# A change to a kernel

A Trainium2 kernel in raw Bass. Each change is traced through the code before it is run; then its result is given, and at the end why.

## The inputs

From the reference program:

~~~python
kernel_name = 'mk_prb_d2_jaxref_r8_9d6a14'
~~~

The reference program's inputs, by name, type and shape:

~~~text
L0_attn_x: float32 [32, 256, 128]
L0_attn_rby: float32 [3]
L0_attn_Wq: float32 [128, 128]
L0_attn_bq: float32 [128]
L0_attn_Wk: float32 [128, 128]
L0_attn_bk: float32 [128]
L0_attn_Wv: float32 [128, 128]
L0_attn_bv: float32 [128]
L0_attn_Wo: float32 [128, 128]
L0_attn_bo: float32 [128]
L0_attn_ln_gamma: float32 [128]
L0_attn_ln_beta: float32 [128]
L0_ffn_Wg: float32 [128, 8]
L0_ffn_W1: float32 [8, 128, 256]
L0_ffn_W2: float32 [8, 256, 128]
L1_attn_qkv_w: float32 [384, 128]
L1_attn_qkv_b: float32 [384]
L1_attn_proj_w: float32 [128, 128]
L1_attn_proj_b: float32 [128]
L1_attn_projection_matrix: float32 [64, 8]
L1_ffn_router_W: float32 [2, 128, 6]
L1_ffn_router_b: float32 [2, 6]
L1_ffn_gate_bias: float32 [2, 6]
L1_ffn_exp_Wup: float32 [6, 128, 128]
L1_ffn_exp_bup: float32 [6, 128]
L1_ffn_exp_Wg: float32 [6, 128, 128]
L1_ffn_exp_bg: float32 [6, 128]
L1_ffn_exp_Wdown: float32 [6, 128, 128]
L1_ffn_exp_bdown: float32 [6, 128]
L1_ffn_share_Wup: float32 [128, 256]
L1_ffn_share_bup: float32 [256]
L1_ffn_share_Wg: float32 [128, 128]
L1_ffn_share_bg: float32 [128]
L1_ffn_share_Wdown: float32 [128, 128]
L1_ffn_share_bdown: float32 [128]
L1_ffn_norm_w: float32 [2, 128]
~~~

## The kernel

This version passes the check below. Parts that the changes do not touch are left out, as marked.

~~~python
import math
from contextlib import ExitStack
import concourse.bass as bass
from concourse import mybir
F32 = mybir.dt.float32
F32R = mybir.dt.float32r
I32 = mybir.dt.int32
ALU = mybir.AluOpType
ACT = mybir.ActivationFunctionType
AX = mybir.AxisListType
P = 128
SEQ = 256
# ... lines 13 to 16 left out
HEADS, HD = 16, 8
# ... lines 18 to 21 left out
BASE = 32
# ... lines 23 to 54 left out
    def __init__(self, eng, sem, base=0):
        self.eng, self.sem, self.base, self.n = eng, sem, base, 0
# ... lines 57 to 66 left out
def carry_wait(core, eng):
    eng.sem_inc(core.passed, 1)
# ... lines 69 to 84 left out
def norm_block(nc, core, x_dram, pack_dram):
    with ExitStack() as ctx:
        sb = lambda name, shape, dt=F32: ctx.enter_context(nc.sbuf_tensor(name, shape, dt))
        sem = lambda name: based(nc, ctx, name)
# ... lines 89 to 108 left out
        def _(sp):
# ... lines 110 to 115 left out
            with sp.Fori(0, TILES // CHUNK // 2 - 1) as i:
                for par in range(2):
                    sp.wait_ge(x_in[par], 16 * i + 16 + BASE)
                    carry_wait(core, sp)
# ... lines 120 to 124 left out
        def _(pool):
            pool.memset(core.minus_half[:, :], -0.5).then_inc(half, 1)
            pool.wait_ge(half, 1 + BASE)
            def inverse_std(c):
                pool.wait_ge(mv_ready, CHUNK * c.n + CHUNK + BASE)
                pool.wait_ge(xn_ready, CHUNK * c.n - CHUNK + BASE)
                carry_wait(core, pool)
# ... lines 132 to 135 left out
                carry_wait(core, pool)
# ... lines 137 to 140 left out
        def _(dve):
            def moments(c):
# ... lines 143 to 147 left out
                carry_wait(core, dve)
# ... lines 149 to 161 left out
        def _(act):
            def move(c):
                act.wait_ge(logits_done, c.n - 1 + BASE)
                for g in range(HALVES):
                    act.wait_ge(turned, HALVES * c.n + g + 1 + BASE)
                    act.activation(xnt[:, c.par, g], ps_t[g][:, :], ACT.Copy).then_inc(xnt_ready, 1)
                    act.activation(core.xnt[:, bass.ds((c.n * HALVES + g) * (GROUP * P), GROUP * P)], ps_t[g][:, :],
                                   ACT.Copy).then_inc(moved, 1)
            def keep(c):
                act.wait_ge(logits_done, c.n + 1 + BASE)
                act.activation(core.probs[:, tiles_of(c), :], ps_l[c.par][:, 0:CHUNK * E0].rearrange("p (t e) -> p t e", e=E0),
                               ACT.Copy).then_inc(logits_kept, 1)
# ... lines 174 to 202 left out
        sem = lambda name: based(nc, ctx, name)
# ... lines 204 to 344 left out
def attention_block(nc, core):
    with ExitStack() as ctx:
        sb = lambda name, shape, dt=F32: ctx.enter_context(nc.sbuf_tensor(name, shape, dt))
        sem = lambda name: based(nc, ctx, name)
# ... lines 349 to 412 left out
        def _(pool):
# ... lines 414 to 438 left out
            def start(q):
                pool.wait_ge(projected, 8 * q.n - 8 + BASE)
                pool.wait_ge(v_made, 2 * q.n - 2 + BASE)
                carry_wait(core, pool)
                pool.tensor_tensor(xpt[:, q.par], core.xnt[:, bass.ds(q.n * SEQ, SEQ)], pe_t[:, :],
                                   ALU.add).then_inc(xpt_ready, 1)
            def upper_half(p, s):
                pool.wait_ge(full_ready, 8 * p.n + s + 1 + BASE)
                pool.wait_ge(split, 8 * p.n + s - 1 + BASE)
                carry_wait(core, pool)
                pool.tensor_copy(upper[:, s % 2], full[:, s % 2]).then_inc(upper_ready, 1)
            def residual(t):
                pool.wait_ge(y_ready, t.n + BASE)
                carry_wait(core, pool)
# ... lines 453 to 459 left out
            def inverse_std(t):
                pool.wait_ge(mv_ready, 2 * t.n + 2 + BASE)
                carry_wait(core, pool)
# ... lines 463 to 465 left out
            def finish(t):
# ... lines 467 to 471 left out
                carry_wait(core, pool)
# ... lines 473 to 488 left out
        def _(sp):
            sp.wait_ge(dve_set, 1 + BASE)
            with sp.Fori(0, BATCH // 2) as i:
                for par in range(2):
                    n = 2 * i + par
                    for pair in range(2):
                        two = slice(2 * pair, 2 * pair + 2)
                        sp.wait_ge(split, 8 * n + 2 * pair + 2 + BASE)
                        carry_wait(core, sp)
                        sp.wait_ge(scored, 8 * n - 12 + 4 * pair + BASE)
                        carry_wait(core, sp)
# ... lines 500 to 505 left out
        def _(dve):
# ... lines 507 to 560 left out
            def sum_y(b):
# ... lines 562 to 569 left out
                carry_wait(core, dve)
# ... lines 571 to 602 left out
        def _(act):
# ... lines 604 to 606 left out
            def biased(p, s, place):
# ... lines 608 to 610 left out
                act.activation(full[:, s % 2], ps_a[place % 2][:, 0:SEQ], ACT.Identity,
                               bias=(bk if isk else bq)[:, g:g + 1], scale=1.0 if isk else factor).then_inc(full_ready, 1)
# ... lines 613 to 616 left out
            def move_o(b, half):
                act.wait_ge(av_done, 8 * b.n + 4 * half + 4 + BASE)
                act.wait_ge(o_turned, 2 * b.n + BASE)
                act.activation(ot[:, 2 * half:2 * half + 2], ps_o[half][:, :].rearrange("p (g q) -> p g q", g=2),
                               ACT.Copy).then_inc(ot_ready, 1)
            def move_at(t):
                act.wait_ge(at_turned, t.n + 1 + BASE)
                act.activation(att[:, :, :].rearrange("p t d -> p (t d)"), ps_o[1][:, 0:256], ACT.Copy).then_inc(att_ready, 1)
# ... lines 625 to 749 left out
def expert_block(nc, core):
    with ExitStack() as ctx:
        sb = lambda name, shape, dt=F32: ctx.enter_context(nc.sbuf_tensor(name, shape, dt))
        sem = lambda name: based(nc, ctx, name)
        pb = lambda name, cols: ctx.enter_context(nc.psum_tensor(name, [P, cols], F32))
        N = GROUP * P
# ... lines 756 to 761 left out
        gate = sb("e_gate", [P, 2, GROUP, E0])
        ps_h = [pb(f"e_ps_h{u}", 512) for u in range(4)]
        ps_y = [pb(f"e_ps_y{u}", 512) for u in range(2)]
        gate_ready, h_made, h_ready, y_made = sem("e_gate_ready"), sem("e_h_made"), sem("e_h_ready"), sem("e_y_made")
# ... lines 766 to 774 left out
        def _(pool):
            with pool.Fori(0, ROUNDS) as i:
                for u in range(2):
# ... lines 778 to 780 left out
                    carry_wait(core, pool)
                    pool.tensor_copy(x_hi[:, u], group).then_inc(x_hi_ready, 1)
                    pool.wait_ge(x_hi_ready, n + 1 + BASE)
                    carry_wait(core, pool)
                    pool.tensor_tensor(x_lo[:, u], group, x_hi[:, u].bitcast(F32), ALU.subtract).then_inc(x_lo_ready, 1)
        @block.tensor
        def _(pe):
            def hidden(n, n_side, e):
                pe.wait_ge(x_lo_ready, n + 1 + BASE)
                for f in range(2):
                    pe.wait_ge(h_ready, (16 * n + 2 * e + f - 3 if e >= 2 else 16 * n) + BASE)
                    product(pe, ps_h[2 * (e % 2) + f][:, :], (w1_hi[:, e, f, :], w1_lo[:, e, f, :]),
                            (x_hi[:, n_side], x_lo[:, n_side])).then_inc(h_made, 1)
            def output(n, e):
                pe.wait_ge(h_ready, 16 * n + 2 * e + 2 + BASE)
# ... lines 796 to 811 left out
        def _(act):
            with act.Fori(0, ROUNDS) as i:
                for u in range(2):
                    n = 2 * i + u
                    for e in range(E0):
                        for f in range(2):
                            act.wait_ge(h_made, 16 * n + 2 * e + f + 1 + BASE)
                            act.wait_ge(y_made, (8 * n + e - 1 if e >= 2 else 8 * n) + BASE)
                            act.activation(hid[:, e % 2, f, :], ps_h[2 * (e % 2) + f][:, :], ACT.Gelu).then_inc(h_ready, 1)
        @block.vector
        def _(dve):
# ... lines 823 to 827 left out
            with dve.Fori(0, ROUNDS) as i:
                for u in range(2):
                    n = 2 * i + u
                    dve.tensor_copy(gate[:, u], core.gates[:, bass.ds(n * GROUP, GROUP), :]).then_inc(gate_ready, 1)
                    dve.wait_ge(gate_ready, n + 1 + BASE)
                    for e in range(E0):
                        dve.wait_ge(y_made, 8 * n + e + 1 + BASE)
                        for t in range(GROUP):
                            ps, out, g = ps_y[e % 2][:, t * P:(t + 1) * P], acc[:, u, t, :], gate[:, u, t, e:e + 1]
# ... lines 837 to 845 left out
def second_block(nc, core, out_dram):
    with ExitStack() as ctx:
        sb = lambda name, shape, dt=F32: ctx.enter_context(nc.sbuf_tensor(name, shape, dt))
        sem = lambda name: based(nc, ctx, name)
        pb = lambda name, cols: ctx.enter_context(nc.psum_tensor(name, [P, cols], F32))
        N = GROUP * P
# ... lines 852 to 854 left out
        EPS = 1e-6
# ... lines 856 to 861 left out
        x_hi = sb("s_x_hi", [P, 2, CYCLES, N], F32R)
# ... lines 863 to 865 left out
        gate_hi = sb("s_gate_hi", [P, STEPS, P], F32R)
        gate_lo = sb("s_gate_lo", [P, STEPS, P], F32R)
        gate_b = sb("s_gate_b", [P, STEPS])
        half_b = sb("s_half_b", [P, STEPS])
        h = sb("s_h", [P, 4, N])
        th = sb("s_th", [P, 2, N])
        h2 = sb("s_h2", [P, 2, N])
        acc = sb("s_acc", [P, 2, GROUP, P])
        down = sb("s_down", [P, STEPS - 1, P])
        msq = sb("s_msq", [P, GROUP])
        rms = sb("s_rms", [P, GROUP])
        sq = sb("s_sq", [P, P])
        g = sb("s_g", [P, GROUP, E1])
        gb = sb("s_gb", [P, GROUP, E1])
        eq = sb("s_eq", [P, GROUP, E1])
        first = sb("s_first", [P, GROUP, E1])
        second = sb("s_second", [P, GROUP, E1])
        top = sb("s_top", [P, GROUP])
        w = sb("s_w", [P, 2, GROUP, 8])
        wt = sb("s_wt", [8, N])
        wp_hi = sb("s_wp_hi", [P, 2, HEADS * M], F32R)
        wp_lo = sb("s_wp_lo", [P, 2, HEADS * M], F32R)
        bp = sb("s_bp", [2, 2, HEADS * M], F32R)
        bp_hi = sb("s_bp_hi", [2, HEADS * M], F32R)
        one_f = sb("s_one_f", [2, P])
        ones = sb("s_ones", [2, P], F32R)
        v = sb("s_v", [P, 2, 2, C, 32])
        fmax = sb("s_fmax", [P, 2, HEADS])
        feat = sb("s_feat", [P, 4, HEADS * M])
        qpt = sb("s_qpt", [P, C, 2, P])
        kvt = sb("s_kvt", [P, 2, P])
        kv = sb("s_kv", [P, C, 32])
        ot = sb("s_ot", [P, 2, 2, P])
        den = sb("s_den", [P, 2, HEADS])
        rec = sb("s_rec", [P, 2, HEADS])
        at = sb("s_at", [P, 2, P])
        att = sb("s_att", [P, 2, P])
        res = sb("s_res", [P, 2, GROUP, P])
        ps_c = pb("s_ps_c", 1024)
        ps_m = pb("s_ps_m", 512)
        ps_u = pb("s_ps_u", 512)
        ps_g = [pb(f"s_ps_g{u}", 512) for u in range(2)]
        ps_d = pb("s_ps_d", 512)
        ps_n = pb("s_ps_n", 512)
        set_pool, set_pe, set_dve, set_act = sem("s_set_pool"), sem("s_set_pe"), sem("s_set_dve"), sem("s_set_act")
        st_ready, mv_ready, ve_ready, rstd_ready = sem("s_st_ready"), sem("s_mv_ready"), sem("s_ve_ready"), sem("s_rstd_ready")
        xn_ready, cur_ready = sem("s_xn_ready"), sem("s_cur_ready")
# ... lines 913 to 919 stand in the diff
        o_own = sem("s_o_own")
        hi_ready, lo_ready = sem("s_hi_ready"), sem("s_lo_ready")
        res_ready, fin_done, written = sem("s_res_ready"), sem("s_fin_done"), sem("s_written")
        JOBS = ("TURN", "GATE", "V", "WT", "KVT", "KV", "OT", "O", "AT", "OUT")
        TURN, GATE, V, WT, KVT, KV, OT, O, AT, OUT = range(len(JOBS))
        made = [sem(f"s_made_{name}") for name in JOBS]
        read = [sem(f"s_read_{name}") for name in JOBS]
        nc.all_engine_barrier()
        block = ctx.enter_context(nc.Block())
        ident = field(core, "ident")
        GROUPS = TILES // GROUP
        TAIL = 5
        CJ = 6
        K0, Q0, K1, TQ0, Q1, TQ1 = range(CJ)
        FEATURES = [(K0, 0, 0), (Q0, 1, 0), (K1, 0, 1), (Q1, 1, 1)]
        tiles = lambda t: slice(t * P, (t + 1) * P)
        weights = lambda name: field(core, name).rearrange("p (e n) -> p e n", n=P)
        up_w, gw_w = weights("up"), weights("gw")
        def step(x):
            if x < NS:
                return (weights("s_up")[:, x, :], field(core, "s_up_b")[:, x:x + 1], field(core, "s_gw"),
                        field(core, "s_gw_b"), E1)
            e = x - NS
            return up_w[:, e, :], field(core, "up_b")[:, e:e + 1], gw_w[:, e, :], field(core, "gw_b")[:, e:e + 1], e
        class Run:
            def __init__(self, i, j):
                self.b, self.j = 4 * i + j, j
                self.side, self.cyc = j % 2, j // 2
                self.group = 2 * i + self.side
        def over_runs(eng, head, slot):
            def window(run, nxt, then):
                for k in range(TAIL, STEPS):
                    slot(k, None, run, nxt)
                for k in range(TAIL):
                    slot(k, run, nxt, then)
            start = Run(0, 0)
            head(start)
            for k in range(TAIL):
                slot(k, None, start, Run(0, 1))
            with eng.Fori(0, GROUPS // 2 - 1) as i:
                for j in range(4):
                    window(Run(i, j), *[Run(i, m) if m < 4 else Run(i + 1, m - 4) for m in (j + 1, j + 2)])
            end = GROUPS // 2 - 1
            for j in range(4):
                window(Run(end, j), *[Run(end, m) if m < 4 else None for m in (j + 1, j + 2)])
        def behind(k, lag, prev, run):
            return (run, k - lag) if k >= lag else (prev, k - lag + STEPS)
        @block.gpsimd
        def _(pool):
            c = Chain(pool, set_pool)
            c.step(pool.tensor_scalar(down[:, 0:E1, :], weights("down"), 0.5, None, ALU.mult))
            c.step(pool.tensor_scalar(down[:, E1, :], field(core, "s_down"), 0.5, None, ALU.mult))
            c.link(pool.memset(v[:, :, :, :, :], 0.0))
            c.step(pool.memset(v[:, :, :, :, HD:HD + 1], 1.0))
            c.step(pool.memset(v[:, :, :, :, 2 * HD + 1:2 * HD + 2], 1.0))
            c.link(pool.memset(w[:, :, :, :], 0.0))
            c.step(pool.memset(w[:, :, :, E1:E1 + 1], float(NS)))
            c.link(pool.memset(one_f[:, :], 1.0))
            c.link(pool.tensor_copy(ones[:, :], one_f[:, :]))
# ... lines 979 to 988 stand in the diff
                pool.tensor_scalar(ve[:, :], mv[:, :, 1], 1e-5, None, ALU.add).then_inc(ve_ready, 1)
                pool.wait_ge(ve_ready, r.group + 1 + BASE)
                pool.tensor_tensor(rstd[:, :], ve[:, :], core.minus_half[:, 0:GROUP], ALU.pow).then_inc(rstd_ready, 1)
            def halve(r):
                pool.wait_ge(read[TURN], r.b + 1 + BASE)
                carry_wait(core, pool)
                pool.tensor_copy(x_hi[:, r.side, r.cyc], curt[:, r.side, r.cyc]).then_inc(hi_ready, 1)
                pool.wait_ge(hi_ready, r.b + 1 + BASE)
                pool.tensor_tensor(x_lo[:, r.side, r.cyc], curt[:, r.side, r.cyc], x_hi[:, r.side, r.cyc].bitcast(F32),
                                   ALU.subtract).then_inc(lo_ready, 1)
            def head(r):
                inverse_std(r)
# ... lines 1001 to 1007 stand in the diff
                if k == 1 and nxt and nxt.cyc == 0:
                    inverse_std(nxt)
                if k == 2 and prev:
                    pool.wait_ge(msq_ready, 4 * prev.b + 4 + BASE)
                    carry_wait(core, pool)
                    pool.tensor_scalar(msq[:, :], msq[:, :], 1.0 / P, EPS, ALU.mult, ALU.add).then_inc(rms_own, 1)
                    pool.wait_ge(rms_own, prev.b + 1 + BASE)
                    pool.tensor_tensor(rms[:, :], msq[:, :], core.minus_half[:, 0:GROUP], ALU.pow).then_inc(rms_ready, 1)
                if k == 4 and prev and prev.cyc == 1:
                    pool.wait_ge(cur_ready, 4 * prev.b + 4 + BASE)
                    pool.wait_ge(read[OUT], prev.b + 1 + BASE)
                    pool.tensor_tensor(res[:, prev.side], res[:, prev.side], cur[:, prev.side, CYCLES],
                                       ALU.add).then_inc(fin_done, 1)
                if k == 7 and run.cyc == 0:
                    pool.wait_ge(written, 16 * run.group - 16 + BASE)
                    carry_wait(core, pool)
                    pool.tensor_tensor(res[:, run.side], core.x[:, bass.ds(run.group * GROUP, GROUP), :],
                                       field(core, "pb").unsqueeze(1).broadcast_to([P, GROUP, P]),
                                       ALU.add).then_inc(res_ready, 1)
            over_runs(pool, head, slot)
        @block.sync
        def _(sp):
            out = out_dram.rearrange("(t p) d -> p t d", p=P)
            with sp.Fori(0, GROUPS // 2) as i:
                for side in range(2):
                    sp.wait_ge(fin_done, 2 * i + side + 1 + BASE)
                    carry_wait(core, sp)
                    sp.dma_start(out[:, bass.ds((2 * i + side) * GROUP, GROUP), :], res[:, side]).then_inc(written, 16)
                    sp.wait_ge(written, 16 * (2 * i + side) + 16 + BASE)
                    carry_wait(core, sp)
            sp.wait_ge(written, 16 * GROUPS + BASE)
        @block.vector
        def _(dve):
            scale = 1.0 / math.sqrt(HD)
            c = Chain(dve, set_dve)
            for i in range(2):
                dve.wait_ge(set_pe, 2 * i + 1 + BASE)
                c.link(dve.tensor_scalar(wp_hi[:, i, :], ps_c[:, :], scale, None, ALU.mult))
                c.link(dve.scalar_tensor_tensor(wp_lo[:, i, :], ps_c[:, :], scale, wp_hi[:, i, :].bitcast(F32),
                                                ALU.mult, ALU.subtract))
                dve.wait_ge(set_pe, 2 * i + 2 + BASE)
                c.link(dve.tensor_scalar(bp_hi[:, :], ps_c[0:2, :], scale, None, ALU.mult))
                lo = qpt[0:2, :, :, :].rearrange("p a b c -> p (a b c)")[:, 0:HEADS * M]
                c.link(dve.tensor_scalar(lo, ps_c[0:2, :], scale, None, ALU.mult))
                c.link(dve.scalar_tensor_tensor(bp[:, i, :], bp_hi[:, :].bitcast(F32),
                                                field(core, "bias_lo")[0:2, :], lo, ALU.mult, ALU.add))
            dve.wait_ge(set_pe, 5 + BASE)
            c.link(dve.tensor_copy(feat[:, 0, :], ps_c[:, :]))
            dve.wait_ge(set_pe, 6 + BASE)
            gates = ps_c[:, :].rearrange("p (x n) -> p x n", n=P)
            c.link(dve.tensor_copy(gate_hi[:, :, :], gates))
            c.link(dve.tensor_tensor(gate_lo[:, :, :], gates, gate_hi[:, :, :].bitcast(F32), ALU.subtract))
            c.link(dve.tensor_tensor(gate_b[:, NS:STEPS], ps_m[:, NS:STEPS], field(core, "gw_b"), ALU.add))
            c.link(dve.tensor_scalar(gate_b[:, 0:NS], ps_m[:, 0:NS], field(core, "s_gw_b"), None, ALU.add))
            c.link(dve.tensor_scalar(half_b[:, :], gate_b[:, :], 0.5, None, ALU.mult))
            for to, x in ((slice(0, NS), weights("s_up")), (slice(NS, STEPS), up_w)):
                c.link(dve.tensor_copy(up_hi[:, to, :], x))
                c.link(dve.tensor_tensor(up_lo[:, to, :], x, up_hi[:, to, :].bitcast(F32), ALU.subtract))
            dve.wait_ge(set_pool, 9 + BASE)
            def best(own, out):
                rev = field(core, "rev_expert")[:, 0:E1].unsqueeze(1).broadcast_to([P, GROUP, E1])
                over_top = top[:, :].unsqueeze(2).broadcast_to([P, GROUP, E1])
                own.link(dve.tensor_reduce(top[:, :], gb[:, :, :], AX.X, ALU.max))
                own.link(dve.tensor_tensor(eq[:, :, :], gb[:, :, :], over_top, ALU.is_equal))
                own.link(dve.tensor_tensor(eq[:, :, :], eq[:, :, :], rev, ALU.mult))
                own.link(dve.tensor_reduce(top[:, :], eq[:, :, :], AX.X, ALU.max))
                own.link(dve.tensor_tensor(out, eq[:, :, :], over_top, ALU.is_equal))
            def logits(r):
                wide = field(core, "router_b")[:, r.cyc * E1:(r.cyc + 1) * E1].unsqueeze(1).broadcast_to([P, GROUP, E1])
                dve.wait_ge(made[GATE], r.b + 1 + BASE)
                dve.tensor_tensor(g[:, :, :], ps_m[:, 0:GROUP * E1].rearrange("p (t e) -> p t e", e=E1), wide,
                                  ALU.add).then_inc(read[GATE], 1)
            def router(r):
                own = Chain(dve, route, 15 * r.b)
                wide = field(core, "gate_b")[:, r.cyc * E1:(r.cyc + 1) * E1].unsqueeze(1).broadcast_to([P, GROUP, E1])
                dve.wait_ge(read[GATE], r.b + 1 + BASE)
                own.link(dve.tensor_tensor(gb[:, :, :], g[:, :, :], wide, ALU.add))
                best(own, first[:, :, :])
                own.link(dve.scalar_tensor_tensor(gb[:, :, :], first[:, :, :], -3e38, gb[:, :, :], ALU.mult, ALU.add))
                best(own, second[:, :, :])
                own.link(dve.tensor_tensor(eq[:, :, :], first[:, :, :], second[:, :, :], ALU.subtract))
                own.link(dve.tensor_tensor(gb[:, :, :], g[:, :, :], eq[:, :, :], ALU.mult))
                dve.tensor_reduce(top[:, :], gb[:, :, :], AX.X, ALU.add).then_inc(tanh_in, 1)
            def routed(r):
                own = Chain(dve, route, 15 * r.b + 14)
                dve.wait_ge(tanh_out, r.b + 1 + BASE)
                own.link(dve.tensor_tensor(eq[:, :, :], eq[:, :, :], top[:, :].unsqueeze(2).broadcast_to([P, GROUP, E1]), ALU.mult))
                dve.tensor_tensor(gb[:, :, :], first[:, :, :], second[:, :, :], ALU.add).then_inc(w_ready, 1)
                dve.wait_ge(w_ready, 3 * r.b + 1 + BASE)
                dve.tensor_tensor(gb[:, :, :], gb[:, :, :], eq[:, :, :], ALU.add).then_inc(w_ready, 1)
                dve.wait_ge(w_ready, 3 * r.b + 2 + BASE)
# ... lines 1099 to 1110 stand in the diff
            def gather(r, x):
                if x == NS - 1:
                    dve.wait_ge(z_made, r.b + 1 + BASE)
                    for t in range(GROUP):
                        dve.tensor_tensor(acc[:, r.side, t, :], cur[:, r.side, r.cyc, t, :], ps_d[:, tiles(t)],
                                          ALU.add).then_inc(acc_step, 1)
                    return
                e = x - NS
                dve.wait_ge(down_made, 8 * r.b + x + 1 + BASE)
                dve.wait_ge(w_ready, 3 * r.b + 3 + BASE)
                for t in range(GROUP):
                    dve.wait_ge(acc_step, SUMS * r.b + 4 * e + 1 + t + BASE)
                    dve.scalar_tensor_tensor(acc[:, r.side, t, :], ps_d[:, tiles(t)], w[:, r.side, t, e:e + 1], acc[:, r.side, t, :],
                                             ALU.mult, ALU.add).then_inc(acc_step, 1)
            def rms_norm(r):
                dve.wait_ge(rms_ready, r.b + 1 + BASE)
                for t in range(GROUP):
                    dve.scalar_tensor_tensor(cur[:, r.side, r.cyc + 1, t, :], acc[:, r.side, t, :], rms[:, t:t + 1],
                                             weights("norm_w")[:, r.cyc, :], ALU.mult, ALU.mult).then_inc(cur_ready, 1)
            def feature(r, i):
                job, _, _ = FEATURES[i]
                ps = ps_c[:, :].rearrange("p (h m) -> p h m", m=M)
                dve.wait_ge(c_made, CJ * r.b + job + 1 + BASE)
                dve.tensor_reduce(fmax[:, i % 2, :], ps, AX.X, ALU.max).then_inc(f_own, 1)
                dve.wait_ge(f_own, 4 * r.b + i + 1 + BASE)
                dve.tensor_tensor(feat[:, i].rearrange("p (h m) -> p h m", m=M), ps,
                                  fmax[:, i % 2, :].unsqueeze(2).broadcast_to([P, HEADS, M]), ALU.subtract).then_inc(c_read, 1)
            def values(r):
                dve.wait_ge(made[V], r.b + 1 + BASE)
                for t in range(2):
                    ins = dve.tensor_tensor(v[:, r.side, t, :, 0:2 * HD + 2].rearrange("p c (a r) -> p c a r", a=2)[:, :, :, 0:HD],
                                            ps_m[:, tiles(t)].rearrange("p (c a r) -> p c a r", c=C, a=2),
                                            field(core, "vb").rearrange("p (c a r) -> p c a r", c=C, a=2), ALU.add)
                    ins.then_inc(v_ready if t == 0 else read[V], 1)
            def kv_mask(r):
                dve.wait_ge(made[KV], r.b + 1 + BASE)
                dve.tensor_tensor(kv[:, :, :].rearrange("p c r -> p (c r)"), ps_n[:, 0:256], field(core, "kv_mask"),
                                  ALU.mult).then_inc(read[KV], 1)
            def normalise(r):
                ps = ps_m[:, :].rearrange("p (t c r) -> p t c r", t=2, c=C)
                own = Chain(dve, o_own, 4 * r.b)
                dve.wait_ge(made[O], r.b + 1 + BASE)
                for t in range(2):
                    dens = ps[:, t, :, 0:18].rearrange("p c (a r) -> p c a r", a=2)[:, :, :, HD]
                    own.step(dve.tensor_scalar(den[:, t, :].rearrange("p (c a) -> p c a", a=2), dens, 64 * EPS, None, ALU.add))
                dve.wait_ge(o_own, 4 * r.b + 2 + BASE)
                own.link(dve.reciprocal(rec[:, :, :], den[:, :, :]))
                for t in range(2):
                    dve.tensor_tensor(at[:, t].rearrange("p (c a r) -> p c a r", c=C, a=2),
                                      ps[:, t, :, 0:18].rearrange("p c (a r) -> p c a r", a=2)[:, :, :, 0:HD],
                                      rec[:, t, :].rearrange("p (c a) -> p c a", a=2).unsqueeze(3).broadcast_to([P, C, 2, HD]),
                                      ALU.mult).then_inc(o_own if t == 0 else read[O], 1)
            def finish(r):
                dve.wait_ge(made[OUT], r.b + 1 + BASE)
                dve.wait_ge(res_ready, r.group + 1 + BASE)
                two = slice(2 * r.cyc, 2 * r.cyc + 2)
                dve.tensor_tensor(res[:, r.side, two, :], ps_n[:, 0:256].rearrange("p (t d) -> p t d", t=2),
                                  res[:, r.side, two, :], ALU.add).then_inc(read[OUT], 1)
            def moments(r):
                for t in range(GROUP):
                    dve.bn_stats(stats[:, t, :], core.x[:, r.group * GROUP + t, :]).then_inc(st_ready, 1)
                dve.wait_ge(st_ready, 4 * r.group + 4 + BASE)
                carry_wait(core, dve)
                for t in range(GROUP):
                    dve.bn_aggr(mv[:, t, :], stats[:, t, :]).then_inc(mv_ready, 1)
            def norm(r):
                dve.wait_ge(rstd_ready, r.group + 1 + BASE)
                for t in range(GROUP):
                    dve.tensor_scalar(cur[:, r.side, 0, t, :], core.x[:, r.group * GROUP + t, :], mv[:, t, 0:1],
                                      rstd[:, t:t + 1], ALU.subtract, ALU.mult).then_inc(xn_ready, 1)
            def head(r):
                moments(r)
                norm(r)
                values(r)
                logits(r)
                router(r)
            def slot(k, prev, run, nxt):
# ... lines 1188 to 1198 stand in the diff
                    finish(prev)
                    rms_norm(prev)
                if nxt and nxt.cyc == 0:
                    if k == 0:
                        moments(nxt)
                    if k == 2:
                        norm(nxt)
                if k == 5 and nxt:
                    values(nxt)
                if k == 6:
                    kv_mask(run)
                    if nxt:
                        logits(nxt)
                if k == 7 and nxt:
                    router(nxt)
                if run and k in (0, 1, 2, 4):
                    feature(run, {0: 0, 1: 1, 2: 2, 4: 3}[k])
            over_runs(dve, head, slot)
        @block.scalar
        def _(act):
            act.wait_ge(set_pool, 9 + BASE)
# ... lines 1220 to 1232 stand in the diff
                act.activation(feat[:, i], feat[:, i], ACT.Exp).then_inc(exped, 1)
                if kq == 0:
                    act.wait_ge(exped, 4 * r.b + i + 1 + BASE)
                    act.activation(feat[:, i], feat[:, i], ACT.Copy, bias=8 * EPS).then_inc(k_ready, 1)
            def q_turned(r, t):
                job = TQ1 if t else TQ0
                act.wait_ge(c_made, CJ * r.b + job + 1 + BASE)
                act.wait_ge(made[OT], r.b + BASE)
                act.activation(qpt[:, :, t, :], ps_c[:, :].rearrange("p (c n) -> p c n", c=C), ACT.Copy,
                               bias=8 * EPS).then_inc(c_read, 1)
            def move(r, job, out, ps):
                act.wait_ge(made[job], r.b + 1 + BASE)
                act.activation(out, ps, ACT.Copy).then_inc(read[job], 1)
            def turn(r):
                move(r, TURN, curt[:, r.side, r.cyc], ps_m[:, :])
            def head(r):
                turn(r)
                top_tanh(r)
            def top_tanh(r):
                act.wait_ge(tanh_in, r.b + 1 + BASE)
                act.activation(top[:, :], top[:, :], ACT.Tanh, scale=0.5).then_inc(tanh_out, 1)
            def slot(k, prev, run, nxt):
                if run:
                    tanh(run, k)
                    up(run, k)
                if k == 1 and prev:
                    move(prev, AT, att[:, :, :].rearrange("p t n -> p (t n)"), ps_n[:, 0:256])
                if run:
                    if k == 1:
                        move(run, WT, wt[:, :], ps_m[0:8, :])
                    if k == 5:
                        move(run, KVT, kvt[:, :, :].rearrange("p a n -> p (a n)"), ps_n[:, 0:256])
                    if k == 7:
                        move(run, OT, ot[:, :, :, :].rearrange("p a t n -> p (a t n)"), ps_n[:, :])
                    if k in (1, 2, 3, 5):
                        exp(run, {1: 0, 2: 1, 3: 2, 5: 3}[k])
                    if k in (3, 6):
                        q_turned(run, k // 6)
                if k == 4 and nxt:
                    turn(nxt)
                if k == 7 and nxt:
                    top_tanh(nxt)
                if k == 2 and prev:
                    act.wait_ge(acc_step, SUMS * prev.b + SUMS + BASE)
                    for t in range(GROUP):
                        act.wait_ge(msq_ready, 4 * prev.b + t + BASE)
                        act.activation(sq[:, :], acc[:, prev.side, t, :], ACT.Square, accum_out=msq[:, t:t + 1]).then_inc(msq_ready, 1)
            over_runs(act, head, slot)
        @block.tensor
        def _(pe):
# ... lines 1283 to 1323 left out
            def comb(r, i):
                job, kq, t = FEATURES[i]
                pe.wait_ge(c_read, CJ * r.b + job + BASE)
                for j in range(2):
                    cols = slice(512 * j, 512 * j + 512)
                    product(pe, ps_c[:, cols], tokens(r, t)[1:], (wp_hi[:, kq, cols], wp_lo[:, kq, cols]), stop=False)
                    last = pe.matmul(ps_c[:, cols], ones[:, :], bp[:, kq, cols], start=False, stop=True)
                last.then_inc(c_made, 1)
            def turn_q(r, t):
                job = TQ1 if t else TQ0
                pe.wait_ge(c_read, CJ * r.b + job + BASE)
                pe.wait_ge(exped, 4 * r.b + 2 + 2 * t + BASE)
                for c in range(C):
                    last = pe.transpose(ps_c[:, tiles(c)], feat[:, 2 * t + 1, tiles(c)], ident)
                last.then_inc(c_made, 1)
# ... lines 1339 to 1363 left out
                    for j in range(4):
                        c = 4 * a + j
                        last = pe.matmul(ps_n[32 * j:32 * j + 32, 256 * a:256 * a + 256], kv[:, c, :],
                                         qpt[:, c, :, :].rearrange("p t n -> p (t n)"), start=True, stop=True)
                last.then_inc(made[OT], 1)
            def turn_attended(r):
                pe.wait_ge(read[OT], r.b + 1 + BASE)
                for t in range(2):
                    for a in range(2):
                        last = pe.transpose(ps_m[:, tiles(2 * t + a)], ot[:, a, t, :], ident)
                last.then_inc(made[O], 1)
            def turn_output(r):
                for t in range(2):
                    last = pe.transpose(ps_n[:, tiles(t)], at[:, t, :], ident)
                last.then_inc(made[AT], 1)
            def project(r):
                for t in range(2):
                    last = pe.matmul(ps_n[:, tiles(t)], att[:, t, :], field(core, "pw"), start=True, stop=True)
                last.then_inc(made[OUT], 1)
            def gate(r, x):
                pe.wait_ge(h2_ready, 8 * r.b + x - 1 + BASE)
                if x == 0:
                    pe.wait_ge(lo_ready, r.b + 1 + BASE)
                product(pe, ps_g[x % 2][:, :], (gate_hi[:, x, :], gate_lo[:, x, :]),
                        (x_hi[:, r.side, r.cyc], x_lo[:, r.side, r.cyc])).then_inc(gate_made, 1)
            def up(r, x):
                pe.wait_ge(h_ready, 8 * r.b + x + BASE)
                product(pe, ps_u[:, :], (up_hi[:, x, :], up_lo[:, x, :]),
                        (x_hi[:, r.side, r.cyc], x_lo[:, r.side, r.cyc])).then_inc(up_made, 1)
            def down_step(r, x):
                pe.wait_ge(h2_ready, 8 * r.b + x + 1 + BASE)
                pe.wait_ge(acc_step, SUMS * r.b + (4 * (x - NS) + 4 if x >= NS else 0) + BASE)
                for t in range(GROUP):
                    last = pe.matmul(ps_d[:, tiles(t)], h2[:, x % 2, tiles(t)],
                                     down[:, step(x)[4], :], start=(x == 0 and t == 0) or x >= NS, stop=x >= NS,
                                     skip_group_check=True)
                last.then_inc(down_made, 1)
            def biases(r):
                pe.wait_ge(read[WT], r.b + 1 + BASE)
                for t in range(GROUP):
                    last = pe.matmul(ps_d[:, tiles(t)], wt[:, tiles(t)], field(core, "down_b")[0:8, :], start=False,
                                     stop=t == GROUP - 1, skip_group_check=True)
                last.then_inc(z_made, 1)
            def head(r):
                turn(r)
                after(TURN, r.b + 1)
                values(r)
# ... lines 1411 to 1423 stand in the diff
                    after(OT, prev.b + 1)
                    turn_attended(prev)
                if k == 1:
                    if prev:
                        after(O, prev.b + 1)
                        turn_output(prev)
                    else:
                        after(GATE, run.b + 1)
                    if run:
                        turn_weights(run)
                if k == 2 and prev:
                    after(AT, prev.b + 1)
                    project(prev)
                if k == 4 and nxt:
                    after(WT, run.b + 1)
                    turn(nxt)
                if k == 5:
                    after(OUT, run.b)
                    key_values(run)
                    if nxt:
                        after(TURN, nxt.b + 1)
                        values(nxt)
                if k == 6:
                    after(KVT, run.b + 1)
                    turn_key_values(run)
                    if nxt:
                        after(V, nxt.b + 1)
                        logits(nxt)
                if k == 7:
                    after(KV, run.b + 1)
                    attend(run)
                if run and k in (0, 1, 2, 4):
                    comb(run, {0: 0, 1: 1, 2: 2, 4: 3}[k])
                if run and k in (3, 6):
                    turn_q(run, k // 6)
            over_runs(pe, head, slot)
def build(nc, x, pack, out, debug=None, stop=None):
    core = Core()
    with ExitStack() as ctx:
        sb = lambda name, shape, dt=F32: ctx.enter_context(nc.sbuf_tensor(name, shape, dt))
        core.passed = ctx.enter_context(nc.semaphore("passed"))
        core.x = sb("x", [P, TILES, P])
        core.pack = sb("pack", [P, PACK])
        core.minus_half = sb("minus_half", [P, 16])
        with ExitStack() as ctx0:
            sb = lambda name, shape, dt=F32: ctx0.enter_context(nc.sbuf_tensor(name, shape, dt))
            core.pack_0 = sb("pack_0", [P, PACK_0])
            core.xnt = sb("xnt", [P, TILES * P])
            core.mean = sb("mean", [P, TILES])
            core.rstd = sb("rstd", [P, TILES])
            core.probs = sb("probs", [P, TILES, E0])
            core.gates = sb("gates", [P, TILES, E0])
            norm_block(nc, core, x, pack)
            choice_block(nc, core)
            attention_block(nc, core)
            if debug and stop == 3:
                debug(nc, core, out)
                return
            expert_block(nc, core)
            if debug and stop == 4:
                debug(nc, core, out)
                return
        second_block(nc, core, out)
def _pack(v):
    import numpy as np
    f = np.float32
    put = {}
    p = np.arange(P)
    put["ident"] = np.eye(P, dtype=f)
    put["same_expert"] = (p[:, None] % E0 == p[None, :] % E0).astype(f)
    c = np.arange(512)
    token = ((c[None, :] // P) * 16 + p[:, None] // E0) * P + c[None, :] % P
    put["rev_index"] = (TILES * P - token).astype(f)
    put["rev_expert"] = np.broadcast_to((E0 - np.arange(E0)).astype(f), (P, E0))
    put["positions"] = np.broadcast_to(np.arange(SEQ, dtype=f), (P, SEQ))
    put["inv_base"] = (10000.0 ** (-2.0 * (p - p % 2) / P)).astype(f)[:, None]
    put["phase"] = np.where(p % 2 == 1, np.pi / 2, 0.0).astype(f)[:, None]
    put["lo_q"] = -((p % 32 // 8) == 2).astype(f)[:, None]
    put["lo_k"] = -((p % 32 // 8) == 1).astype(f)[:, None]
    put["ones_k"] = ((p % 32 == 24) | (p % 32 == 25)).astype(f)[:, None]
    put["bias_lo"] = -(p == 1).astype(f)[:, None]
    cc = np.arange(256) % 32
    put["kv_mask"] = ((cc[None, :] // 9 == p[:, None] // 64) & (cc[None, :] < 18)).astype(f)
    wide = lambda a: np.broadcast_to(np.asarray(a).reshape(1, -1), (P, np.asarray(a).size))
    put["rby"] = wide(v["L0_attn_rby"])
# ... lines 1509 to 1562 left out
~~~

## The check

Each version is built for the chip and then run in the instruction-level simulator with its race detector on. The run must end, and the outputs must be finite and agree with the reference within bounds. A version can fail by a data race, a semaphore race, a deadlock, NaN or inf, wrong values, a read of memory that it has not written, or a refusal by the build. The simulator fills memory that was never written with NaN and refuses most reads of bytes that still belong to an earlier tile. The race detector takes semaphore waits and drains, with what follows from them, as order. Queue order serves between TensorE's matmuls and transposes, except in the row-tile case below; on another engine it does not order a compute instruction's write after an earlier compute instruction's read, whatever the distance. It also counts as data races, when nothing orders them, two engines on one PSUM bank and 32-partition quadrant, reads included; two matmuls from different row tiles of one tiling mode into one bank and quadrant; and two Pool instructions in which different Q7 cores both read or both write the same 16 partitions, the cores being counted from each operand's start partition. A wait on an engine's compute instruction covers its earlier compute instructions. Most reads of SBUF or PSUM bytes last written under another tensor's name are refused, padding included.

## Change 1, to the kernel above

~~~diff
--- before.py
+++ after.py
@@ -913,7 +913,7 @@
         c_made, c_read = sem("s_c_made"), sem("s_c_read")
         up_made, h_ready, gate_made, th_ready = sem("s_up_made"), sem("s_h_ready"), sem("s_gate_made"), sem("s_th_ready")
         th_own, h2_ready, down_made, acc_step = sem("s_th_own"), sem("s_h2_ready"), sem("s_down_made"), sem("s_acc_step")
-        p_ready = [sem("s_p_ready_even"), sem("s_p_ready_odd")]
+        p_ready = sem("s_p_ready")
         route, tanh_in, tanh_out, w_ready = sem("s_route"), sem("s_tanh_in"), sem("s_tanh_out"), sem("s_w_ready")
         z_made, msq_ready, rms_own, rms_ready = sem("s_z_made"), sem("s_msq_ready"), sem("s_rms_own"), sem("s_rms_ready")
         v_ready, f_own, exped, k_ready = sem("s_v_ready"), sem("s_f_own"), sem("s_exped"), sem("s_k_ready")
@@ -979,10 +979,7 @@
             def silu(r, x):
                 pool.wait_ge(h_ready, 8 * r.b + x + 1 + BASE)
                 pool.wait_ge(th_ready, 8 * r.b + x + 1 + BASE)
-                carry_wait(core, pool)
-                pool.tensor_scalar(th[:, x % 2], th[:, x % 2], 1.0, None, ALU.add).then_inc(th_own, 1)
-                pool.wait_ge(th_own, 4 * r.b + x // 2 + 1 + BASE)
-                pool.tensor_tensor(th[:, x % 2], th[:, x % 2], h[:, x % 4], ALU.mult).then_inc(p_ready[1], 1)
+                pool.tensor_tensor(th[:, x % 2], th[:, x % 2], h[:, x % 4], ALU.mult).then_inc(p_ready, 1)
             def inverse_std(r):
                 pool.wait_ge(mv_ready, 4 * r.group + 4 + BASE)
                 carry_wait(core, pool)
@@ -1001,7 +998,7 @@
                 halve(r)
             def slot(k, prev, run, nxt):
                 r, x = behind(k, 1, prev, run)
-                if r and x % 2:
+                if r:
                     silu(r, x)
                 if k == 5 and nxt:
                     halve(nxt)
@@ -1099,12 +1096,7 @@
                 dve.wait_ge(made[WT], r.b + BASE)
                 dve.tensor_scalar(w[:, r.side, :, 0:E1], gb[:, :, :], 0.5, None, ALU.mult).then_inc(w_ready, 1)
             def silu(r, x):
-                if x % 2 == 0:
-                    dve.wait_ge(h_ready, 8 * r.b + x + 1 + BASE)
-                    dve.wait_ge(th_ready, 8 * r.b + x + 1 + BASE)
-                    dve.scalar_tensor_tensor(th[:, x % 2], th[:, x % 2], 1.0, h[:, x % 4], ALU.add,
-                                             ALU.mult).then_inc(p_ready[0], 1)
-                dve.wait_ge(p_ready[x % 2], 4 * r.b + x // 2 + 1 + BASE)
+                dve.wait_ge(p_ready, 8 * r.b + x + 1 + BASE)
                 dve.wait_ge(down_made, 8 * r.b + x - 1 + BASE)
                 dve.scalar_tensor_tensor(h2[:, x % 2], ps_g[x % 2][:, :], gate_b[:, x:x + 1], th[:, x % 2],
                                          ALU.add, ALU.mult).then_inc(h2_ready, 1)
@@ -1188,11 +1180,11 @@
                 r, x = behind(k, 1, prev, run)
                 if r:
                     silu(r, x)
-                if k == 0 and run:
-                    routed(run)
                 r, x = behind(k, 2, prev, run)
                 if r and x >= NS - 1:
                     gather(r, x)
+                if k == 0 and run:
+                    routed(run)
                 if k == 0 and prev:
                     normalise(prev)
                 if k == 3 and prev:
@@ -1220,13 +1212,15 @@
             act.wait_ge(set_dve, 20 + BASE)
             def up(r, x):
                 act.wait_ge(up_made, 8 * r.b + x + 1 + BASE)
-                act.wait_ge(p_ready[x % 2], 4 * r.b + x // 2 - 1 + BASE)
+                act.wait_ge(p_ready, 8 * r.b + x - 3 + BASE)
                 act.activation(h[:, x % 4], ps_u[:, :], ACT.Identity, bias=step(x)[1]).then_inc(h_ready, 1)
             def tanh(r, x):
                 act.wait_ge(gate_made, 8 * r.b + x + 1 + BASE)
                 act.wait_ge(h2_ready, 8 * r.b + x - 1 + BASE)
                 act.activation(th[:, x % 2], ps_g[x % 2][:, :], ACT.Tanh, bias=half_b[:, x:x + 1],
-                               scale=0.5).then_inc(th_ready, 1)
+                               scale=0.5).then_inc(th_own, 1)
+                act.wait_ge(th_own, 8 * r.b + x + 1 + BASE)
+                act.activation(th[:, x % 2], th[:, x % 2], ACT.Copy, bias=1.0).then_inc(th_ready, 1)
             def exp(r, i):
                 job, kq, t = FEATURES[i]
                 act.wait_ge(c_read, CJ * r.b + job + 1 + BASE)
@@ -1411,13 +1405,14 @@
                 after(V, r.b + 1)
                 logits(r)
             def slot(k, prev, run, nxt):
+                if run:
+                    gate(run, k)
                 r, x = behind(k, 2, prev, run)
                 if r:
                     down_step(r, x)
                     if x == NS - 1:
                         biases(r)
                 if run:
-                    gate(run, k)
                     up(run, k)
                 if k == 0 and prev:
                     after(GATE, prev.b + 2) if run else after(WT, prev.b + 1)
~~~

### Trace

1. Hunks in order.
 - `p_ready` becomes one semaphore instead of an even/odd pair.
 - Pool `silu` loses its `carry_wait`, its `+1` pass and its `th_own` wait. It keeps one `tensor_tensor` on `th[:, x % 2]` and `h[:, x % 4]`.
 - Pool `slot` calls `silu` for every x, not only odd x.
 - DVE `silu` loses its even branch and waits `p_ready` at `8 * r.b + x + 1`.
 - DVE `slot` puts `routed(run)` after `gather`.
 - ACT `up` waits `p_ready` at `8b+x-3`. ACT `tanh` now increments `th_own`, waits on it, and adds 1.0 in place with a Copy that increments `th_ready`.
 - PE `slot` issues `gate(run, k)` before `down_step`.

2. Does each semaphore have one incrementing engine and matching counts? `p_ready` is incremented only by Pool, once per (b, x) in order, so (b, x) brings it to 8b+x+1. For b=0, x=0 the DVE waits for 1; for b=3, x=7 it waits for 32, which is the 32nd increment. `th_own` was Pool's at four per run; now ACT alone raises it, eight per run, and the wait `8b+x+1` matches. No Pool wait on `th_own` remains in the printed lines. No wait can be met by another engine's increment.

3. Is `h` reused too early? `up(x)` overwrites `h[x % 4]`, last read by Pool for x-4, whose increment brings `p_ready` to 8b+x-3. That is the new threshold. For b=1, x=0 it is 5, which is run 0's x=4, slot 0 of `h`. For b=0, x=0 to 3 the value is at most 0 beyond BASE and passes at once.

4. Is `th` protected? `tanh(x)` waits `h2_ready` at 8b+x-1, so the DVE has finished x-2, the last reader of `th[x % 2]`. That DVE instruction had waited for Pool's x-2, so Pool's in-place product is ordered too. The in-place Copy on ACT reads what Tanh wrote, and the `th_own` wait between them orders this pair. Pool waits `th_ready`, raised by the Copy, before it reads or writes `th`.

5. Does the DVE still have an order on `ps_g[x % 2]`? The even branch's direct `h_ready` and `th_ready` waits are gone. The chain is PE gate, `gate_made`, ACT Tanh, `th_own`, Copy, `th_ready`, Pool product, `p_ready`, DVE. The Tanh read of the bank ends before the Copy starts, so ACT and DVE do not meet on the bank. The next gate into that bank, x+2, waits `h2_ready` 8b+x+1, which is the DVE's read of x. The bank is covered if waits on Pool pass their order through.

6. Does the removed `carry_wait` break that? Its printed line is `eng.sem_inc(core.passed, 1)`. Here both Pool waits stand immediately before the one instruction that uses them and that raises `p_ready`. The residual finish on Pool, `pool.wait_ge(read[OUT], ...)` followed by `tensor_tensor`, has the same form without it, though its consumers lean less on what came before. The check counts what follows from waits as order, so the printed lines give the chain. This remains the least certain point.

7. Does moving `gate` ahead of `down_step` stall PE? `gate(run, k)` waits `h2_ready` 8b+k-1. `down_step(k-2)` waits `h2_ready` 8b+(k-2)+1, the same number. At k=0, `gate(run, 0)` waits 8b-1, the previous run's x=6, made in DVE slot 7, and `lo_ready` b+1 from Pool's `halve(nxt)` in slot 5. At k=1 it waits 8b, made by DVE `silu(prev, 7)` in slot 0, whose own need is `down_made` 8b-2, that is x=5, issued in PE slot 7. No gate depends on the down step it now precedes. `ps_d` and `ps_g` are separate tensors.

8. Does moving `routed` stall the DVE? From `down` sized STEPS-1 with E1+1 entries, and steps up to 7, NS is 2. In slot 0 `gather(prev, 6)` waits `down_made` for x=6, which PE issues in its slot 0 after `gate(run, 0)`; neither needs `routed(run)`. `routed(run)` feeds `turn_weights` at PE slot 1, read by ACT at slot 1 and by `biases` at slot 3, all later. `w` is written on `run.side`, while `gather(prev)` reads the other side; `w_ready` 3*prev.b+3 was reached a run earlier.

9. Does Pool's fuller schedule close a cycle? In slot k Pool does `silu(k-1)` first, needing ACT's slot k-1 results, and then its other work.
 - Slot 2 then waits `msq_ready`, raised at the end of ACT slot 2, which needs `gather(prev, 7)` from DVE slot 1; DVE slot 1 needs Pool slot 1 only.
 - Slot 1 then waits `mv_ready` from DVE slot 0, which needs only Pool's slot-0 silu.
 - Slot 5 then waits `read[TURN]` from ACT slot 4.
 - Slot 7 then waits `written`, whose DMA follows the finish in an earlier slot 4.
 ACT `up(k)` needs Pool slot k-3. Every dependence points to an earlier place.

10. First and last trips. In the first slot 0 there is no previous run, so `behind` gives None on Pool and DVE alike. In the closing tail, `run` is None; slot 0 handles x=7 of the last run on Pool and DVE, and its Tanh and Copy were issued in slot 7. PE skips `gate` under `if run`.

11. Operands and values. Pool takes two SBUF float32 inputs and touches no PSUM. ACT Copy with an immediate bias is already used as `bias=8 * EPS`. The value is (tanh+1)*h, then (gate+bias) times that, as before. Successive Pool instructions use the same partitions per core on alternate `th` halves. No new buffer is introduced.

12. Forecast: no stall, count error or value change follows. The riskiest access is the DVE's read of `ps_g[x % 2]` without its own `th_ready` wait; `dve.wait_ge(p_ready, 8 * r.b + x + 1 + BASE)` closes it through Pool's `th_ready` wait. The version is expected to pass, with the dropped `carry_wait` as the remaining doubt, toward a data race.

Verdict before the run: it passes the check (chance of passing: 77 in 100).

### Result

The version passed the check.

## Why change 1 passed

A near version failed with a data race:

~~~text
RaceCondition: Single-core race (core 0)
READ(s_x_hi) without proper synchronization with prior op WRITE(s_x_hi) which is Pool instruction #647, but this READ is only synchronized with Pool instructions through #646.
Prior Instruction I-5430 :  PL TensorCopy out=[dt.float32r@s_x_hi_set:[[2048, 128], [1, 512]]] in=[dt.float32@s_curt_set:[[2048, 128], [1, 512]]]  update:S[s_hi_ready]++1
Current Instruction I-9159 :  PE Matmult wait:S[s_c_read]>=32 out=[dt.float32@s_ps_c_set:[[1024, 128], [1, 512]]] in=[dt.float32r@s_wp_hi_set:[[2048, 128], [1, 512]], dt.float32r@s_x_hi_set:[[2048, 128], [1, 128]]] start_tensor_calc=True stop_tensor_calc=False tile_size=(128, 128) tile_position=(0, 0) 
~~~

From that version to this one (the hunks that bear on the fault; 7 others are left out):

~~~diff
--- before.py
+++ after.py
@@ -1412,8 +1406,6 @@
                 logits(r)
             def slot(k, prev, run, nxt):
-                if run and k in (0, 1, 2, 4):
-                    comb(run, {0: 0, 1: 1, 2: 2, 4: 3}[k])
-                if run and k in (3, 6):
-                    turn_q(run, k // 6)
+                if run:
+                    gate(run, k)
                 r, x = behind(k, 2, prev, run)
                 if r:
@@ -1421,6 +1413,4 @@
                     if x == NS - 1:
                         biases(r)
-                if run:
-                    gate(run, k)
                 if run:
                     up(run, k)
@@ -1458,4 +1448,8 @@
                     after(KV, run.b + 1)
                     attend(run)
+                if run and k in (0, 1, 2, 4):
+                    comb(run, {0: 0, 1: 1, 2: 2, 4: 3}[k])
+                if run and k in (3, 6):
+                    turn_q(run, k // 6)
             over_runs(pe, head, slot)
 def build(nc, x, pack, out, debug=None, stop=None):
~~~

An easily broken place in the changed tensor block is the order of `gate(run, k)` and `comb`. `comb(r, i)` reads `x_hi`, but its only printed wait is `pe.wait_ge(c_read, CJ * r.b + job + BASE)`, which says nothing of Pool's `halve`. In printed code the wait for Pool's halves is inside `gate`: `if x == 0: pe.wait_ge(lo_ready, r.b + 1 + BASE)`. As `lo_ready` is raised after `hi_ready`, one wait covers both tiles. TensorE issues its waits in queue order, so it also covers every later matmul of that run, `up` and `comb` included.

The near version put `comb` first in the slot, ahead of `gate(run, 0)`. Its message names the pair: Pool's TensorCopy into `s_x_hi`, with `update:S[s_hi_ready]++1`, and a Matmult with `wait:S[s_c_read]>=32` reading `s_x_hi`. With `BASE = 32`, `6 * b + job` is 0, so this is run 0's `comb` for `K0`, synchronized only "through #646". The passing version puts `gate` at the front of the slot and `comb` at its end, so the wait precedes it. The rule, that a read needs a wait or an explicit drain, or what follows from them, to cover the write, comes from the check and the message. The other edits drop Pool's `th_own` wait and the DVE's own `h_ready` and `th_ready` waits; Pool's waits on `h_ready` and `th_ready`, and then `p_ready`, carry the order to the DVE.

On a chip. No chip run of this version is shown, and a pass in the simulator leaves that open.

The trace in hindsight. The forecast was right. Steps 2 to 5 decided the new semaphore chain, and their counts hold. Step 7 came nearest the real risk: it quoted `lo_ready` b+1 at `gate(run, 0)`, but only as a possible stall, and no step asked which matmuls rely on that wait, `comb` among them.

Step 9 is false in "DVE slot 1 needs Pool slot 1 only" and "needs only Pool's slot-0 silu". In slot 1 `gather(prev, 7)` also waits `down_made` and `w_ready`; in slot 0 the DVE passes `tanh_out`, `down_made` and `made[O]` before `moments`. Its no-cycle result stands.

Step 6 left a doubt about the removed `carry_wait`; the pass settles that doubt for the checker.

To carry over. When instructions are reordered on the tensor queue, list which later reads rely on a wait held inside another helper, here `lo_ready` inside `gate` at x == 0, and check that this helper still comes before each of them.
